# A change to a kernel

A Trainium2 kernel in raw Bass. Each change is traced through the code before it is run; then its result is given, and at the end why.

## The inputs

From the reference program:

~~~python
kernel_name = 'mk_early_fusion_embed_d2_tok_img768_r4_f64e65'
~~~

The reference program's inputs, by name, type and shape:

~~~text
x: float32 [8, 2, 128, 128]
x_txt: int32 [8, 128]
mask_BS_i2_0: int32 [8, 128]
L0_tok_proj_w: float32 [192, 512]
L0_tok_proj_b: float32 [192]
L0_tok_pos_emb: float32 [1, 64, 192]
L0_txt_token_table: float32 [8000, 192]
L0_txt_segm_table: float32 [3, 192]
L0_attn_W_biv: float32 [192, 192]
L0_attn_b_biv: float32 [192]
L0_attn_W_decay: float32 [1, 192]
L0_attn_b_decay: float32 [1]
L0_attn_W_in: float32 [192, 192]
L0_attn_b_in: float32 [192]
L0_ffn_router_w: float32 [192, 8]
L0_ffn_router_b: float32 [8]
L0_ffn_w1: float32 [8, 192, 288]
L0_ffn_b1: float32 [8, 288]
L0_ffn_w2: float32 [8, 288, 192]
L0_ffn_b2: float32 [8, 192]
L1_attn_qkv_w: float32 [576, 192]
L1_attn_proj_w: float32 [192, 192]
L1_attn_proj_b: float32 [192]
L1_ffn_ln_gamma: float32 [192]
L1_ffn_ln_beta: float32 [192]
L1_ffn_router_w: float32 [192, 8]
L1_ffn_w1: float32 [8, 192, 768]
L1_ffn_w2: float32 [8, 768, 192]
~~~

## The kernel

This version passes the check below. Parts that the changes do not touch are left out, as marked.

~~~python
from contextlib import ExitStack
import numpy as np
import concourse.bass as bass
from concourse import mybir
F32 = mybir.dt.float32
BF16 = mybir.dt.bfloat16
I32 = mybir.dt.int32
U32 = mybir.dt.uint32
ALU = mybir.AluOpType
ACT = mybir.ActivationFunctionType
AX = mybir.AxisListType.X
P = 128
B, NPATCH, NTXT, D = 8, 64, 128, 192
T = NPATCH + NTXT
NTOK = B * T
NJ = NTOK // P
NPJ = B * NPATCH // P
KC = 96
NK = D // KC
PD = 512
VOCAB, NSEG = 8000, 3
NB = D // 3
NCH = 4
NE = 8
TOPK = 2
NA = TOPK * NJ
NT = NTOK * TOPK // P + NE - 1
HID0, HID1 = 288, 768
HC0, HC1 = 96, 128
NK3 = D // 64
HALF1 = HID1 // 2
W1R = NK3 * HALF1
NH, HD = 12, 16
ROWS = NTOK + P
NPAD = 8
OROWS = NTOK + NPAD * P
EPS = 1e-5
TCH = 64
NCHUNK = T // TCH
PBLK = (8,) * 7
PAIRS = sum(PBLK)
PAIR0 = T - 2 * PAIRS
RING = 4
NWARM = 12
YRING = 8
SCAT0 = 2 * NA // (2 * YRING)
NV = 2
C1 = 3.140625
C2 = np.pi - C1
MAGIC = 1.5 * 2.0 ** 23
C_ID, C_IOTA, C_MASK = 0, P, 2 * P
KV = KC + KC // HD
C_THR = C_MASK + KV
C_RST = C_THR + NJ
C_TOK = C_RST + NE * NJ
C_PAD = C_TOK + NA
C_PADQ = C_PAD + 1
C_EPS, C_HPI, C_PART, C_MAGIC = C_PADQ + 32, C_PADQ + 33, C_PADQ + 34, C_PADQ + 35
C_EPS2 = C_MAGIC + 2
C_TOK1 = C_EPS2 + 1
C_LAND = C_TOK1 + NA
C_PAD1 = C_LAND + 32
NCON0 = C_PAD1 + 32
C_TRI, C_ONE = NCON0, NCON0 + P
NCONST = NCON0 + 2 * P
LANDED = [16 * (SCAT0 + (i - 1) // YRING + 1) if i else 16
          for i in range(32)]
LAND = (min(LANDED[1:]) - 16, max(LANDED))
WQ = 3 * D + NE + 1
DL = D + NE
WKV = D + DL
def build(nc, x, out):
    ctx = ExitStack()
    with ctx:
        def sb(name, shape, dt=F32):
            return ctx.enter_context(nc.sbuf_tensor(name, shape, dt))
        def sem(name):
            return ctx.enter_context(nc.semaphore(name))
        class Chain:
            def __init__(self, eng, s):
                self.eng, self.sem, self.n = eng, s, 0
            def __call__(self, ins):
                self.n += 1
                ins.then_inc(self.sem, 1)
                self.eng.wait_ge(self.sem, self.n)
        DX = D + 64
        D2 = DX + TOPK
        xd = [nc.dram_tensor(f"xn_rows{l}", [ROWS, w], F32, kind="Internal").ap() for l, w in enumerate((D, D2))]
        ybuf = nc.dram_tensor("expert_rows", [NT * P, D], F32, kind="Internal").ap()
        con = sb("con", [P, NCONST])
        ident = con[:, C_ID:C_ID + P]
        iota = con[:, C_IOTA:C_IOTA + P]
        sinpos = sb("sinpos", [P, D])
        segid = sb("segid", [NSEG, 2])
        bp = sb("bp", [P, 2, D])
        h = sb("h", [P, NJ, D])
        xn = sb("xn", [P, NJ, D])
        a1 = sb("a1", [P, NJ, D])
        xT = sb("xT", [P, NK, NTOK])
        st = sb("st", [P, NJ, 6])
        mv = sb("mv", [P, NJ, 2])
        std = sb("std", [P, NJ])
        rstd = sb("rstd", [P, NJ])
        nmr = sb("nmr", [P, NJ])
        ids = sb("ids", [P, B], I32)
        ids2 = sb("ids2", [P, B], I32)
        segt = sb("segt", [NSEG, D])
        wst = sb("wst", [KC + 1, NK, 4, P])
        rw0 = sb("rw0", [KC + 1, NK, NE])
        rsum = sb("rsum", [P, 2, NE])
        corr = sb("corr", [P, NJ, NE])
        rw1 = sb("rw1", [KC + 1, NK, NE])
        rwg = sb("rwg", [KC, NK, NE])
        z = sb("z", [P, 3, NH])
        gb = sb("gb", [KC, 3, NK])
        sd2 = sb("sd2", [P, 2, NJ])
        rs2 = sb("rs2", [P, 2, NJ])
        nm2 = sb("nm2", [P, 2, NJ])
        onep = sb("onep", [P, NJ])
        lgx = sb("lgx", [P, NJ, NE])
        base = sb("base", [P, NJ, NE])
        gb2 = sb("gb2", [P, 2, NK3])
        prw = sb("prw", [KC + 1, NK, DL])
        lgs = sb("lgs", [P, NJ, NE])
        mx = sb("mx", [P, NJ, 8])
        ix = sb("ix", [P, NJ, 8], U32)
        ex = sb("ex", [P, NJ, NE + 2])
        idxf = sb("idxf", [P, NJ, 2])
        oh = sb("oh", [P, 2, NJ, NE])
# ... lines 130 to 136 left out
        slf = sb("slf", [P, 4, NA])
        sli = sb("sli", [P, 3, NA], I32)
        iotab = sb("iotab", [P, P], BF16)
        colb = sb("colb", [P, NA], BF16)
        tileb = sb("tileb", [P, NA], BF16)
# ... lines 142 to 230 left out
        oneA = reg3[:, 0:NA * P // 2].bitcast(BF16).rearrange("p (a r) -> p a r", a=NA)
# ... lines 232 to 236 left out
        oneT = reg3[:, NA * P // 2:NA * (P + 32) // 2].bitcast(BF16).rearrange("p (a q) -> p a q", a=NA)
        oneB = a1[:, :, :].rearrange("p j n -> p (j n)")[:, 0:NA * NV * 16].bitcast(BF16).rearrange(
            "p (a v q) -> p a v q", a=NA, v=NV)
# ... lines 240 to 246 left out
        ys = a1[:, 0:YRING, :]
        NPAIR = NJ // 2
# ... lines 249 to 268 left out
        xt_psum = sem("xt_psum"); xT_ready = sem("xT_ready")
# ... lines 270 to 286 left out
        scat = [sem(f"scat{s}") for s in range(YRING)]
        tx_mm = sem("tx_mm"); tx_ev = sem("tx_ev"); g1_mm = sem("g1_mm"); act_done = sem("act_done")
        w1r_act = sem("w1r_act"); w2r_act = sem("w2r_act"); w1r_dve = sem("w1r_dve")
        th_mm = sem("th_mm"); th_ev = sem("th_ev"); g2_mm = sem("g2_mm"); y_ev = sem("y_ev")
        y_st = [sem(f"y_st{s}") for s in range(YRING)]
# ... lines 292 to 318 left out
        XT_BASE = {1: 0, 2: NPAIR, 3: NPAIR + 2}
# ... lines 320 to 350 left out
        def theta_of(act, c):
            S = sets[c]
            act.wait_ge(th2_ready, c + 1)
            nc.scalar.activation(S.th[:, 1], S.th[:, 0], ACT.Sqrt, scale=0.25).then_inc(th_ready, 1)
        def root_of(act, c):
            act.wait_ge(twice_ready, 1)
            nc.scalar.activation(sets[c].rd[:, 0], chunk(dec, c), ACT.Sqrt).then_inc(rd_ready, 1)
        def turns_of(act, link, c):
            S = sets[c]
            act.wait_ge(th_ready, c + 1)
            link(nc.scalar.activation(S.yy[:, 0], S.th[:, 1], ACT.Identity, bias=con[:, C_MAGIC:C_MAGIC + 1],
                                      scale=float(1.0 / np.pi)))
            link(nc.scalar.activation(S.yy[:, 0], S.yy[:, 0], ACT.Identity, bias=con[:, C_MAGIC + 1:C_MAGIC + 2]))
            nc.scalar.activation(S.nn[:, 0], S.yy[:, 0], ACT.Copy, scale=-C1)
            nc.scalar.activation(S.nn[:, 1], S.yy[:, 0], ACT.Copy, scale=-C2).then_inc(turns_ready, 1)
        def trig_of(act, link, c):
            sine_of(act, c)
            cosine_of(act, link, c)
        def sine_of(act, c):
            S = sets[c]
            act.wait_ge(y_ready, c + 1)
            nc.scalar.activation(S.trig[:, 0], S.yy[:, 0], ACT.Sin).then_inc(sin_ready, 1)
        def cosine_of(act, link, c):
            S = sets[c]
            link(nc.scalar.activation(S.trig[:, 1], S.yy[:, 0], ACT.Abs))
            nc.scalar.activation(S.trig[:, 2], S.trig[:, 1], ACT.Sin, bias=con[:, C_HPI:C_HPI + 1],
                                 scale=-1.0).then_inc(trig_ready, 1)
        def recip_of(dve, V, link, c):
            S = sets[c]
            dve.wait_ge(th_ready, c + 1)
            link(V.tensor_scalar(S.rk[:, 0], S.th[:, 1], 2.0, 1e-8, ALU.mult, ALU.max))
            V.reciprocal(S.rk[:, 0], S.rk[:, 0]).then_inc(rk_ready, 1)
        def turns(l, i, ring):
            return l * sum(1 for n in range(NT) if n % ring == i % ring) + i // ring
        def wait_results(eng, done):
            for s in range(YRING):
                eng.wait_ge(done[s], 16 * (sum(1 for i in range(NT) if i % YRING == s) + (0 if done is y_st else SCAT0)))
        @block.sync
        def _(sp):
            sp.dma_start(projT, x["projT"].rearrange("(k p) n -> p k n", p=P)).then_inc(ld_patch, 16)
            for q in range(2):
                ts = slice(q * PD // 2, (q + 1) * PD // 2)
                sp.dma_start(patchT[:, :, ts], x["patchT"].rearrange("(k p) t -> p k t", p=P)[:, :, ts]
                             ).then_inc(ld_half[q], 16)
            sp.dma_start(bp[0:NPATCH, 0, :], x["pos"]).then_inc(ld_pos, 16)
            sp.dma_start(bp[NPATCH:P, 0, :], x["pos"]).then_inc(ld_pos, 16)
            sp.dma_start(bp[:, 1, :], x["projb"].partition_broadcast(P)).then_inc(ld_pos, 16)
            sp.dma_start(con[:, 0:NCON0], x["consts"][:, 0:NCON0]).then_inc(ld_con, 16)
            for k in range(NK):
                sp.dma_start(wst[0:KC, k, :, :], x["wst"][k * KC:(k + 1) * KC, :, :]).then_inc(ld_wst, 16)
            sp.dma_start(wst[KC:KC + 1, 1, :, :], x["wst_b"]).then_inc(ld_wst, 16)
            sp.wait_ge(gath[1], 32)
            sp.dma_start(con[:, NCON0:NCONST], x["consts"][:, NCON0:NCONST]).then_inc(ld_con1, 16)
            for k in range(NK):
                rows = slice(k * KC, (k + 1) * KC)
                sp.dma_start(rw0[0:KC, k, :], x["rw0"][rows, :]).then_inc(ld_rt, 16)
                sp.dma_start(rw1[0:KC, k, :], x["rw1"][rows, :]).then_inc(ld_rt, 16)
                sp.dma_start(prw[0:KC, k, 0:D], x["prT"][rows, :]).then_inc(ld_attn, 16)
            sp.dma_start(rw0[KC:KC + 1, 1, :], x["rb0"]).then_inc(ld_rt, 16)
            sp.dma_start(idw, x["idw"].rearrange("p (c w) -> p c w", c=3)).then_inc(ld_idw, 16)
            sp.dma_start(gb[:, :, :], x["gb"]).then_inc(ld_rt, 16)
            sp.dma_start(gb2[:, :, :], x["gb2"]).then_inc(ld_rt, 16)
            sp.dma_start(prw[KC:KC + 1, 1, 0:D], x["prb"]).then_inc(ld_attn, 16)
            sp.wait_ge(xn_ready, NJ)
            sp.wait_ge(zero_ready, 1)
            sp.dma_start(xd[0][NTOK:ROWS, :], zero).then_inc(zero_done, 16)
            sp.dma_start(xd[1][NTOK:ROWS, 0:D], zero).then_inc(zero_done, 16)
            sp.dma_start(xd[1][NTOK:ROWS, D:D2], zero[:, 0:D2 - D]).then_inc(zero_done, 16)
            sp.dma_start(out[NTOK:NTOK + P, :], zero).then_inc(zero_done, 16)
            for e in range(NE):
                sp.dma_start(w1a[0:KC, e, :, :], x["w1a"][e].rearrange("(k p) f -> p k f", p=KC)).then_inc(ld_ffn0, 16)
                sp.dma_start(w2a[0:KC, e, :, :], x["w2a"][e].rearrange("(c p) n -> p c n", p=KC)).then_inc(ld_ffn0, 16)
            sp.dma_start(w1a[KC:KC + 1, :, 1, :], x["b1a"].rearrange("(a e) f -> a e f", a=1)).then_inc(ld_ffn0, 16)
            sp.dma_start(w2a[KC:KC + 1, :, 2, :], x["b2a"].rearrange("(a e) n -> a e n", a=1)).then_inc(ld_ffn0, 16)
            for g in range(3):
                js = slice(4 * g, 4 * g + 4)
                sp.wait_ge(xn_ready, NJ + 4 * g + 4)
                sp.dma_start(tok_rows(xd[0])[:, js, :], xn[:, js, :]).then_inc(xd_written, 16)
            sp.dma_start(qkvw[:, 0, :], x["qkvT"][0:P, :]).then_inc(ld_attn, 16)
            sp.dma_start(qkvw[:, 1, :], x["qkvT"][D - P:D, :]).then_inc(ld_attn, 16)
# ... lines 431 to 446 stand in the diff
            for i0, i1 in ((0, NBP - 1), (NBP - 1, NBP)):
                sp.wait_ge(xn5_ready, 3 * i1)
                of = xn[:, 3 * i0:3 * i1, :].rearrange("p (i v) n -> p i v n", v=3)
                pat = slice(i0, i1)
                for c, n in ((slice(0, D), D), (slice(D, DX), DX - D)):
                    sp.dma_start(tok_rows(xd[1])[:, pat, c], of[:, :, 0, 0:n]).then_inc(xd_written, 16)
                    for a in range(2):
                        sp.dma_start(tok_rows(xd[1])[:, NPJ + 2 * i0 + a:NPJ + 2 * i1:2, c],
                                     of[:, :, 1 + a, 0:n]).then_inc(xd_written, 16)
            sp.wait_ge(gate_ready, 1)
            sp.dma_start(tok_rows(xd[1][:, DX:D2]), gate2[:, :, :]).then_inc(xd_written, 16)
            sp.wait_ge(res_done, NBP)
            sp.dma_start(tok_rows(out), h[:, :, :]).then_inc(stored, 16)
            sp.wait_ge(stored, 32)
            wait_results(sp, scat)
        @block.gpsimd
        def _(pool):
            link = Chain(pool, pool_self)
            nc.gpsimd.memset(warm, 1.0).then_inc(warm_ready, 1)
            nc.gpsimd.memset(zero, 0.0).then_inc(zero_ready, 1)
            link(nc.gpsimd.memset(basew, 0.0))
            pool.wait_ge(ids_ready, 1)
            for b in range(B):
                pool.indirect_dma_start(xn[:, NPJ + b, :], None, x["table"],
                                        bass.IndirectOffsetOnAxis(ap=ids2[:, b:b + 1], axis=0)
                                        ).then_inc(gath[b // 2], 16)
            G = nc.gpsimd
            def angle_left(c):
                S = sets[c]
                pool.wait_ge(turns_ready, c)
                link(G.tensor_tensor(S.nn[:, 0], S.nn[:, 0], S.th[:, 1], ALU.add))
                G.tensor_tensor(S.yy[:, 0], S.nn[:, 0], S.nn[:, 1], ALU.add).then_inc(y_ready, 1)
            def quaternion(c):
                S = sets[c]
                pool.wait_ge(trig_ready, c + 1)
                pool.wait_ge(rd_ready, c + 1)
                G.tensor_tensor(S.fq[:, 1], S.trig[:, 2], S.rd[:, 0], ALU.mult).then_inc(q0_ready, 1)
                link(G.tensor_tensor(S.fq[:, 0], S.trig[:, 0], S.rd[:, 0], ALU.mult))
                pool.wait_ge(rk_ready, c + 1)
                link(G.tensor_tensor(S.fq[:, 0], S.fq[:, 0], S.rk[:, 0], ALU.mult))
                G.tensor_tensor(S.v, chunk(biv, c), S.fq[:, 0:1].to_broadcast(b3), ALU.mult).then_inc(v_ready, 1)
                pool.wait_ge(v_ready, c)
                G.tensor_tensor(S.vv[:, 0:2], S.v[:, 0:2], S.v[:, 1:3], ALU.mult)
                G.tensor_tensor(S.vv[:, 2], S.v[:, 2], S.v[:, 0], ALU.mult).then_inc(vv_ready, 1)
                pool.wait_ge(q0_ready, c)
                G.tensor_tensor(S.qk, S.v, S.fq[:, 1:2].to_broadcast(b3), ALU.mult).then_inc(qk_ready, 1)
            theta2(G, pool, link, 1)
            pool.wait_ge(ev_act, 5)
            late = dec[:, :, NPATCH:T]
            G.tensor_scalar(late, late, 1.0, 0.0, ALU.add, ALU.max).then_inc(twice_ready, 1)
            theta2(G, pool, link, 2)
            angle_left(1)
            quaternion(1)
            angle_left(2)
            pool.wait_ge(rsum_ready, 1)
            pool.wait_ge(std_ready, ln_sem(1, 2))
            t8 = [P, NJ - NPJ, NE]
            link(G.tensor_tensor(lgx[:, NPJ:NJ, :], lgx[:, NPJ:NJ, :], std[:, NPJ:NJ].unsqueeze(2).to_broadcast(t8),
                                 ALU.mult))
            link(G.tensor_tensor(base[:, NPJ:NJ, :], mv[:, NPJ:NJ, 0:1].to_broadcast(t8),
                                 rsum[:, 0:1, :].to_broadcast(t8), ALU.mult))
            two = "p (a t) e -> p a t e"
            G.tensor_tensor(basew[:, :, 0, :].rearrange("p t (a e) -> p a t e", a=2),
                            base[:, NPJ:NJ, :].rearrange(two, a=2), lgx[:, NPJ:NJ, :].rearrange(two, a=2),
                            ALU.add).then_inc(base_ready, 1)
            quaternion(2)
            for b, n in enumerate(PBLK):
                i0 = PAIR0 + 2 * sum(PBLK[:b])
                first, second = Mt[:, i0:i0 + 2 * n:2], Mt[:, i0 + 1:i0 + 2 * n:2]
                pool.wait_ge(m_ready, (i0 + 2 * n - 1) // TCH + 1)
                if b == 0:
                    pool.wait_ge(ev_act, 8)
                if b >= 2:
                    pool.wait_ge(pair_mm, b - 1)
                for k in range(3):
                    for r in range(3):
                        ins = nc.gpsimd.tensor_tensor(term[b % 2][k][:, 0:n, :, r, :],
                                                      second[:, :, :, r, k:k + 1].to_broadcast([P, n, NCH, 4]),
                                                      first[:, :, :, k, :], ALU.mult)
                    ins.then_inc(term_ready, 1)
            for first, end in zip(ODD, ODD[1:]):
                n, i0, i1 = end - first, PAIR0 + 2 * first, PAIR0 + 2 * end
                pool.wait_ge(hist_copied, (i1 - 2 - 1) // SLOTS + 1)
                for r in range(3):
                    ins = G.tensor_tensor(podd[:, 0:n, :, r, :], Mt[:, i0:i1:2, :, r, :], hist[:, i0:i1:2], ALU.mult)
                link(ins)
                link(G.tensor_tensor(podd[:, 0:n, :, :, 0:2], podd[:, 0:n, :, :, 0:2], podd[:, 0:n, :, :, 2:4], ALU.add))
                link(G.tensor_tensor(hist[:, i0 + 1:i1:2, :, 0:3], podd[:, 0:n, :, :, 0], podd[:, 0:n, :, :, 1], ALU.add))
            pool.sem_inc(odd_ready, 1)
            def route_share(l):
                G = nc.gpsimd
                pool.wait_ge(slot_ready, l + 1)
                for a in range(NAACT, NAP[l]):
                    G.tensor_scalar(oneA[:, a, :], iotab[:, :], slf[:, 2, a:a + 1], None,
                                    ALU.is_equal).then_inc(oneP_ready, 1)
            def gather(l, i):
                if i >= RING:
                    pool.wait_ge(tx_ev if l else tx_mm, l * NT + i - RING + 1)
                pool.indirect_dma_start(xs[:, i % RING, 0:(D, D2)[l]], None, xd[l],
                                        bass.IndirectOffsetOnAxis(ap=idxs[:, i:i + 1], axis=0)
                                        ).then_inc(xs_ready[i % RING], 16)
            def rows_written(l):
                pool.wait_ge(xd_written, 16 * (3, 16)[l])
                pool.wait_ge(zero_done, 16 * 4)
                pool.wait_ge(route_done, l + 1)
            def first_dma():
                rows_written(0)
                for i in range(NT):
                    gather(0, i)
            def results_back(n):
                for q in (2 * n, 2 * n + 1):
                    for k, buf in enumerate((xn, a1)):
                        a, g = k * NJ + ORDER[q], 2 * q + k
                        pool.indirect_dma_start(buf[:, q, :], None, ybuf,
                                                bass.IndirectOffsetOnAxis(ap=sli[:, 0, a:a + 1], axis=0)
                                                ).then_inc(scat[g % YRING], 16)
            def second_dma():
                def write(i):
                    pool.wait_ge(y_ev, NT + i + 1)
                    if i == 1:
                        pool.wait_ge(scat[0], 16 * (SCAT0 + 1))
                    if i >= 2:
                        landed = pool.value_load(land[0:1, i:i + 1], min_val=LAND[0], max_val=LAND[1])
                        pool.wait_ge(scat[(i - 1) % YRING], landed)
                        pool.sem_inc(turn_come, 1)
                        pool.wait_ge(scat[(i - 2) % YRING], 16 * (SCAT0 + turns(0, i - 2, YRING) + 1))
                    pool.indirect_dma_start(out, bass.IndirectOffsetOnAxis(ap=idx2[:, i:i + 1], axis=0),
                                            ys[:, i % YRING, :], None, compute_op=ALU.add).then_inc(scat[i % YRING], 16)
                rows_written(1)
                ahead = RING + 2
                for i in range(ahead):
                    gather(1, i)
                pool.wait_ge(stored, 32)
                pool.wait_ge(land_ready, 1)
                for i in range(NT):
                    if i + ahead < NT:
                        gather(1, i + ahead)
                    write(i)
            route_share(0)
            first_dma()
            wait_results(pool, y_st)
            results_back(0)
            link(nc.gpsimd.memset(vb[:, :, KC:KV], 1.0))
# ... lines 590 to 596 stand in the diff
                pool.wait_ge(rstd_ready, ln_sem(4, i))
                link(nc.gpsimd.tensor_scalar(onep[:, c], rs2[:, 0, c], 1.0, None, ALU.add))
                pool.wait_ge(xn5_ready, 3 * i + 3)
                for n, j in enumerate(trio(i)):
                    q = 3 * i + n
                    ins = nc.gpsimd.tensor_scalar(h[:, j, :], h[:, j, :], onep[:, q:q + 1], nm2[:, 0, q:q + 1],
                                                  ALU.mult, ALU.add)
                ins.then_inc(res_done, 1)
            route_share(1)
            second_dma()
        @block.scalar
        def _(act):
            link = Chain(act, act_self)
            act.dma_start(ids[:, :], x["ids"]).then_inc(ld_ids, 16)
            act.dma_start(lab, x["labels"].partition_broadcast(NSEG)).then_inc(ld_lab, 16)
            act.dma_start(segid[:, :], x["consts"][0:NSEG, C_PART:C_PART + 2]).then_inc(ld_segid, 16)
            act.dma_start(segt[:, :], x["segm"]).then_inc(ld_seg, 16)
            act.dma_start(sinpos[:, :], x["sinpos"]).then_inc(ld_sin, 16)
            act.wait_ge(ld_con, 16)
            link(nc.scalar.activation(std[:, 0:1], con[:, C_EPS:C_EPS + 1], ACT.Sqrt))
            def ln_std(n, g):
                m = ln_sem(n, g)
                js = ln_cols(n, g)
                act.wait_ge(var_ready, m)
                if n == 4:
                    nc.scalar.activation(sd2[:, 1, js], mv[:, js, 1], ACT.Sqrt, bias=con[:, C_EPS2:C_EPS2 + 1],
                                         scale=1.0 + EPS)
                nc.scalar.activation(sd2[:, 0, js] if n == 4 else std[:, js], mv[:, js, 1], ACT.Sqrt,
                                     bias=con[:, C_EPS:C_EPS + 1]).then_inc(std_ready, 1)
            def ln_norm(n, g, src):
                act.wait_ge(rstd_ready, ln_sem(n, g))
                if n == 2 and g == 0:
                    for i in range(4):
                        last = nc.scalar.activation(nmr[:, i:i + 1], mv[:, i, 0:1], ACT.Identity, scale=rstd[:, i:i + 1])
                    link(last)
                    link(nc.scalar.activation(nmr[:, 0:4], nmr[:, 0:4], ACT.Copy, scale=-1.0))
                for j, i in zip(GROUPS[n][g], range(NJ)[ln_cols(n, g)]):
                    nc.scalar.activation(xn[:, i, :], src[:, j, :], ACT.Identity,
                                         bias=nmr[:, i:i + 1], scale=rstd[:, i:i + 1]).then_inc(xn_ready, 1)
            ln_std(1, 0)
            ln_norm(1, 0, h)
            def squares_q0(c):
                act.wait_ge(q0_ready, c)
                nc.scalar.activation(sets[c].cs[:, 0], sets[c].fq[:, 1], ACT.Square).then_inc(cs_ready, 1)
            def keep_decay(n, ps, t0, t1):
                act.wait_ge(proj_mm, n)
                nc.scalar.activation(dec[:, :, t0:t1], ps, ACT.Tanh, scale=0.5).then_inc(ev_act, 1)
            def keep_injection(n, cc, ps, t0, t1):
                act.wait_ge(proj_mm, n)
                nc.scalar.activation(Mt[:, t0:t1, :, cc, 3].rearrange("p t a -> p a t"), ps, ACT.Copy).then_inc(ev_act, 1)
            def text(bk):
                return bank[bk][:, :].rearrange("p (a t) -> p a t", a=NCH)
            def text_injection(cc):
                keep_injection(12 + cc, cc, text(INJ_BANK[cc]), NPATCH, T)
            def xt_evac(q):
                act.wait_ge(xt_psum, q + 1)
                col = 256 * (q % NPAIR)
                nc.scalar.activation(xT[0:KC, :, col:col + 256],
                                     bank[q % 2][0:KC, :].rearrange("p (k t) -> p k t", k=NK),
                                     ACT.Copy).then_inc(xT_ready, 1)
            def norm5(i):
                act.wait_ge(rstd_ready, ln_sem(4, i))
                for n, j in enumerate(trio(i)):
                    q = 3 * i + n
                    nc.scalar.activation(xn[:, q, :], h[:, j, :], ACT.Identity, bias=nm2[:, 1, q:q + 1],
                                         scale=rs2[:, 1, q:q + 1]).then_inc(xn5_ready, 1)
            xt_evac(1)
            ln_std(1, 1)
            act.wait_ge(proj_mm, 3)
            squares_of(act, 0)
            ln_norm(1, 1, h)
            xt_evac(2)
            xt_evac(3)
            ln_std(1, 2)
            theta_of(act, 0)
            nc.scalar.activation(scr[:, 0:1], con[:, 0:1], ACT.Silu)
            keep_decay(7, dec0, 0, NPATCH)
            act.wait_ge(ld_con1, 16)
            act.wait_ge(ev_act, 1)
            nc.scalar.activation(setA.rd[:, 0], chunk(dec, 0), ACT.Identity,
# ... lines 677 to 785 left out
            def experts(l, func, hid):
                def nonlin(i, p):
                    act.wait_ge(g1_mm, l * NT + i + 1)
# ... lines 789 to 801 left out
                def copy_w2(i, p, e):
                    if i >= 2:
                        act.wait_ge(g2_mm, l * NT + i - 1)
# ... lines 805 to 817 left out
                for i in range(NT):
                    if l and i + 2 < NT:
                        e = copy_w1(i + 2, i % 2)
                    if i + 1 < NT:
                        nonlin(i + 1, (i + 1) % 2)
                    if l and i + 2 < NT:
# ... lines 824 to 835 left out
            def xt3_evac(q):
                act.wait_ge(xt_psum, XT_BASE[3] + q + 1)
                nc.scalar.activation(xT3[:, q, :], bank[q % 2][:, 0:3 * P], ACT.Copy).then_inc(xT_ready, 1)
# ... lines 839 to 896 left out
        def _(dve):
# ... lines 898 to 936 left out
            def xt_evac_pair(n, q):
                dve.wait_ge(xt_psum, XT_BASE[n] + q + 1)
                V.tensor_copy(xT[0:KC, :, 256 * q:256 * q + 256],
                              bank[q % 2][0:KC, :].rearrange("p (k t) -> p k t", k=NK)).then_inc(xT_ready, 1)
# ... lines 941 to 972 left out
            V.tensor_copy(colb[:, :], con[:, C_TOK:C_TOK + NA])
# ... lines 974 to 1086 left out
            def route(l):
# ... lines 1088 to 1168 left out
                bq = [P, NA, 32]
# ... lines 1170 to 1174 left out
                for a in range(NAP[l], NA):
# ... lines 1176 to 1207 left out
            def experts(l, hid, hc):
                nhc = hid // hc
                def evac_x(i, p):
                    dve.wait_ge(tx_mm, l * NT + i + 1)
# ... lines 1212 to 1230 left out
                def evac_h(i, p):
                    dve.wait_ge(th_mm, l * NT + i + 1)
                    V.tensor_copy(hTs[0:hc, p, 0:nhc * P], bank[4 + p][0:hc, 0:nhc * P]).then_inc(th_ev, 1)
                def evac_y(i):
                    s = i % YRING
                    dve.wait_ge(g2_mm, l * NT + i + 1)
                    if i >= YRING:
                        dve.wait_ge((y_st, scat)[l][s], 16 * (turns(0, i, YRING) + l * SCAT0))
                    if l == 0:
                        V.tensor_copy(ys[:, s, :], bank[6 + i % 2][:, 0:D]).then_inc(y_ev, 1)
                    else:
                        y0, y1 = (bank[b][:, 0:D] for b in Y_BANKS[i == NT - 1])
                        link(V.tensor_scalar(ys[:, s, :], y0, gs[:, i:i + 1], None, ALU.mult))
                        V.scalar_tensor_tensor(out=ys[:, s, :], in0=y1, scalar=gs[:, i:i + 1],
                                               in1=ys[:, s, :], op0=ALU.mult, op1=ALU.add).then_inc(y_ev, 1)
# ... lines 1246 to 1251 left out
                if l == 0:
                    evac_x(2, 0)
                    for i in range(NT):
                        if i + 3 < NT:
# ... lines 1256 to 1259 left out
                    evac_y(NT - 1)
                    return
                for i in range(NT):
                    if i + 2 < NT:
# ... lines 1264 to 1279 left out
            V.tensor_copy(colb[:, :], con[:, C_TOK1:C_TOK1 + NA])
# ... lines 1281 to 1284 left out
            def rows_back(n):
                for g in range(4 * n, 4 * n + 4):
                    dve.wait_ge(scat[g % YRING], 16 * (g // YRING + 1))
# ... lines 1288 to 1434 left out
        def _(pe):
# ... lines 1436 to 1468 left out
            def t_pair(n, q):
                m = XT_BASE[n]
# ... lines 1471 to 1476 left out
                if m + q >= 2:
                    pe.wait_ge(xT_ready, m + q - 1)
# ... lines 1479 to 1483 left out
            def logits():
                pe.wait_ge(pair_ready, len(PBLK))
                pe.wait_ge(xT_ready, XT_BASE[2] + 2)
# ... lines 1487 to 1491 left out
            def ranks(l):
# ... lines 1493 to 1500 left out
                order = [*range(NAACT, NAP[l]), *range(half), *range(NAP[l], NA), *range(half, NAACT)]
                keep_busy((16, 14)[l], 2)
                pe.wait_ge(oneB_ready, l + 1)
                for n, a in enumerate(order):
# ... lines 1505 to 1508 left out
                    else:
                        pe.wait_ge(one_ready, l * (NA - NAP[0]) + a - NAP[l] + 1)
                    ins = MM(bank[6][:, 0:NV * 32], oneA[:, a, :],
                             oneB[:, a, 0:NV, :].rearrange("p v q -> p (v q)"),
                             start=(n == 0), stop=(n == NA - 1))
                ins.then_inc(inv_mm, 1)
                keep_busy((24, 16)[l], 7)
            def experts(l, hid, hc, w1, w2, biased):
# ... lines 1517 to 1522 left out
                def t_x(i):
# ... lines 1524 to 1529 left out
                    else:
                        if i >= 2:
                            pe.wait_ge(tx_ev, NT + (i if i > 2 else 1))
# ... lines 1533 to 1541 left out
                def g1(i, p, e):
                    pe.wait_ge(tx_ev, l * NT + i + 1)
# ... lines 1544 to 1562 left out
                def t_h(i, p):
                    pe.wait_ge(act_done, l * NT + i + 1)
# ... lines 1565 to 1567 left out
                def g2(i, p, e):
                    if l == 0:
                        pe.wait_ge(th_ev, i + 1)
                    else:
                        pe.wait_ge(act_done, NT + i + 1)
                        pe.wait_ge(w2r_act, i + 1)
                    if l:
                        if i < NT - 1:
                            pe.wait_ge(y_ev, NT + i)
                    elif i >= 2:
                        pe.wait_ge(y_ev, i - 1)
                    for c in range(nhc):
# ... lines 1580 to 1585 left out
                        for a in range(2):
                            rs = slice(64 * a, 64 * a + 64)
                            ins = MM(bank[Y_BANKS[i == NT - 1][a]][:, 0:D], hT2[rs, p, c * P:(c + 1) * P],
# ... lines 1589 to 1594 left out
                if l == 0:
# ... lines 1596 to 1601 left out
                    for i in range(NT):
                        if i + 2 < NT:
                            e.append(expert_of(i + 2))
                        if i + 3 < NT:
                            t_x(i + 3)
                        t_h(i, i % 2)
                        if i + 2 < NT:
# ... lines 1609 to 1611 left out
                    g2(NT - 1, (NT - 1) % 2, e[NT - 1])
# ... lines 1613 to 1616 left out
                for i in range(NT):
                    if i + 2 < NT:
                        t_x(i + 2)
                    if i + 1 < NT:
# ... lines 1621 to 1637 left out
            pe.wait_ge(xT_ready, 2)
# ... lines 1639 to 1653 left out
            pe.wait_ge(xT_ready, NPAIR)
# ... lines 1655 to 1735 left out
            pe.wait_ge(xT_ready, XT_BASE[2] + 2)
# ... lines 1737 to 1772 left out
            pe.wait_ge(scat[3], 16)
            keep_busy(12, 6)
            def rows_t(n, attended):
                pe.wait_ge(xn_ready, 2 * NJ + 2 * n + 2)
                pe.wait_ge(xT_ready, XT_BASE[3] + n - 1)
# ... lines 1778 to 1783 left out
            def kv_mms(n):
                pe.wait_ge(xT_ready, XT_BASE[3] + n + 1)
# ... lines 1786 to 1858 left out
            def t_att(i):
                pe.wait_ge(att_ready, 2 * i + 2)
                pe.wait_ge(xT_ready, XT_BASE[3] + min(NPAIR, 4 + 2 * i))
# ... lines 1862 to 1919 left out
def constants():
# ... lines 1921 to 1931 left out
    c[:, C_TOK:C_TOK + NA] = P * np.arange(NA)[None, :]
# ... lines 1933 to 1943 left out
    c[:, C_TOK1:C_TOK1 + NA] = P * np.concatenate([order, NJ + order])[None, :]
# ... lines 1945 to 1986 left out
    be = a["L1_ffn_ln_beta"].reshape(NK, KC).T
# ... lines 1988 to 2004 left out
~~~

## The check

Each version is built for the chip and then run in the instruction-level simulator with its race detector on. The run must end, and the outputs must be finite and agree with the reference within bounds. A version can fail by a data race, a semaphore race, a deadlock, NaN or inf, wrong values, a read of memory that it has not written, or a refusal by the build. The simulator fills memory that was never written with NaN and refuses most reads of bytes that still belong to an earlier tile. The race detector takes semaphore waits and drains, with what follows from them, as order. Queue order serves between TensorE's matmuls and transposes, except in the row-tile case below; on another engine it does not order a compute instruction's write after an earlier compute instruction's read, whatever the distance. It also counts as data races, when nothing orders them, two engines on one PSUM bank and 32-partition quadrant, reads included; two matmuls from different row tiles of one tiling mode into one bank and quadrant; and two Pool instructions in which different Q7 cores both read or both write the same 16 partitions, the cores being counted from each operand's start partition. A wait on an engine's compute instruction covers its earlier compute instructions. Most reads of SBUF or PSUM bytes last written under another tensor's name are refused, padding included.

## Change 1, to the kernel above

~~~diff
--- before.py
+++ after.py
@@ -431,16 +431,18 @@
             sp.dma_start(qkvw[0:64, 2, :], x["qkvT"][P:D, :]).then_inc(ld_attn, 16)
             sp.dma_start(qkvw[64:P, 2, :], x["qkvT"][0:64, :]).then_inc(ld_attn, 16)
             sp.dma_start(prn, x["prN"].rearrange("(k p) n -> p k n", p=KC)).then_inc(ld_attn, 16)
-            for i in range(NT):
-                sp.wait_ge(y_ev, i + 1)
-                sp.dma_start(ybuf[i * P:(i + 1) * P, :], ys[:, i % YRING, :]).then_inc(y_st[i % YRING], 16)
-            for e in range(NE):
+            def load_expert(e):
                 part = w1b[:, e, :].rearrange("p (k f) -> p k f", k=NK3)
                 src = x["w1b"][e].rearrange("(k p) f -> p k f", p=64)
                 sp.dma_start(part[0:64], src[:, :, 0:HALF1]).then_inc(ld_ffn1, 16)
                 sp.dma_start(part[64:P, 0:2], src[:, 1:3, HALF1:HID1]).then_inc(ld_ffn1, 16)
                 sp.dma_start(part[64:P, 2:3], src[:, 0:1, HALF1:HID1]).then_inc(ld_ffn1, 16)
                 sp.dma_start(w2b[:, e, :, :], x["w2b"][e].rearrange("(c p) n -> p c n", p=HC1)).then_inc(ld_ffn1, 16)
+            for i in range(NT):
+                sp.wait_ge(y_ev, i + 1)
+                sp.dma_start(ybuf[i * P:(i + 1) * P, :], ys[:, i % YRING, :]).then_inc(y_st[i % YRING], 16)
+                if 3 <= i < 27 and i % 3 == 0:
+                    load_expert(i // 3 - 1)
             sp.wait_ge(zero_done, 16 * 4)
             sp.dma_start(out[NTOK + P:OROWS, :].rearrange("(g p) n -> g p n", p=P),
                          xd[1][NTOK:ROWS, 0:D].unsqueeze(0).to_broadcast([NPAD - 1, P, D])).then_inc(stored, 16)
@@ -590,7 +592,6 @@
             results_back(1)
             nc.gpsimd.memset(attT[KC:KC + 1, 1, :], 1.0).then_inc(att_ones, 1)
             for n in range(2, NPAIR):
-                pool.wait_ge(xT_ready, XT_BASE[3] + n - 1)
                 results_back(n)
             for i in range(NBP):
                 c = slice(3 * i, 3 * i + 3)
~~~

### Trace

1. Hunk 1 (sync queue): the `for e in range(NE)` loads become `load_expert(e)`, called inside the `ybuf` store loop when `3 <= i < 27 and i % 3 == 0`. It touches `w1b`, `w2b`, `ld_ffn1`, `y_ev` and `y_st`. Hunk 2 (Pool queue): `pool.wait_ge(xT_ready, XT_BASE[3] + n - 1)` before `results_back(n)`, n = 2..5, is removed. It touches `xn`, `a1`, `ybuf` and `scat`.

2. Count of loads. NT = 1536*2/128 + 7 = 31. Trips i = 3, 6, ..., 24 give e = 0, 1, ..., 7, and i = 27 is excluded. Eight calls with four DMAs each give 32 increments of 16, as before and in the same expert order. No `ld_ffn1` threshold can change its total, so this count agrees.

3. Does the earlier load write bytes in use? Previously expert 0 loaded after `wait_ge(y_ev, 31)`; now it loads after `wait_ge(y_ev, 4)`. By then the layer 0 routing and the recurrence before it have finished, while `w1a`, `w2a`, `hTs`, `xs` and `ys` remain live. The declarations of `w1b` and `w2b` are left out, so an overlap with live layer 0 buffers cannot be shown or excluded. No fault is drawn from this hunk.

4. Could the sync queue stall? `load_expert` contains no wait. Store i still waits only for `y_ev` i+1, and `evac_y` for i >= 8 waits for `y_st[s]` at 16*(i//8). The added DMAs are not waited on there. No cycle appears.

5. The removed wait, semaphore side. `results_back(n)` runs q = 2n, 2n+1 and k = 0, 1 with g = 2q + k, so g = 4n..4n+3, each incrementing `scat[g % YRING]` by 16. With YRING = 8, n = 0 uses scat 0-3 (g 0-3), n = 1 uses scat 4-7 (g 4-7), n = 2 uses scat 0-3 again (g 8-11), n = 3 uses 4-7, n = 4 uses 0-3 (g 16-19), and n = 5 uses 4-7 (g 20-23).

6. Who waits? `rows_back(n)` on Vector has `dve.wait_ge(scat[g % YRING], 16 * (g // YRING + 1))`. For g = 0 that is `scat[0] >= 16`, for g = 8 it is 32, for g = 16 it is 48. PE also has `pe.wait_ge(scat[3], 16)`.

7. What kept g = 8 from being issued before g = 0 had been consumed? XT_BASE[3] = NPAIR + 2 = 8. At n = 2 the removed line waited for `xT_ready` 9: the first evacuated pair of the third transpose series. `rows_t(0)` on PE waits for `xn_ready`, which is 2*NJ + 2, so pair 0 has been normalised from the rows that came back. The chain from n = 2 to `rows_back(0)` was therefore closed by that line; at n = 5 it waited for 12, the pair n = 3. The distance of two groups exactly matches the reuse of four semaphores out of eight.

8. Does another line give the same order? Between the calls Pool runs `wait_results(pool, y_st)` before n = 0, the linked memset of `vb`, and the memset of `attT`. None waits for `scat` or for anything after `rows_back(0)`. In the loop n = 2..5 only `results_back(n)` is left. All 24 gathers can be in flight together.

9. Does the one SWDGE queue order the completions? The Trainium skill's DMA page says that each of up to 16 engines posts its own +1, and that two DMAs in flight sharing one semaphore let a wait for 16 pass before the first has fully landed. It also says that DMAs through one queue are not ordered in completion. So `scat[0] >= 16` can be met by a mix of g = 0 and g = 8 increments, and rows of `xn[:, 0, :]` may be read before they land.

10. Memory side of the same gathers. `xn[:, q]` and `a1[:, q]` are distinct slices for each q. The `ys` ring in `a1[:, 0:8]` is drained by `wait_results(pool, y_st)` for slots 0-7, and slots 8-11 are outside `ys`. The removed wait is not needed to free those ring slots. The wrong read comes from the ambiguous count rather than from a reused slot.

11. Later use of `scat`: layer 1 thresholds start from SCAT0 = 48//16 = 3 turns, and each semaphore still gets three increments of 16 from the gathers. The totals hold; only the intermediate waits at 16 and 32 lose their meaning.

12. Weighing. Hunk 1 remains uncertain only through hidden declarations. Hunk 2 leaves the waits on `scat[0..7]` at 16 and 32 open to increments of two or three unordered gathers, and no printed line closes this. The expected first failure is a semaphore race on `scat`, with a data race on the gathered rows as its consequence.

Verdict before the run: it fails with a semaphore race (chance of passing: 5 in 100).

### Result

The version failed with a semaphore race.

~~~text
SemaphoreRace: Pool (I-585) increments semaphore 202:scat0 from 16 to 32 and is not ordered after DVE (I-4231)'s wait for it >= 16, which can be met by Pool (I-558) (incremented it to 16) and also by this update: on hardware the wait may pass after either.
~~~

## Trying a fix

Steps 5 to 9 found it: Pool's I-585 is the g = 8 gather of `results_back(2)`, lifting `scat0` to 32. DVE's I-4231 is `rows_back(0)` waiting for 16, meant for I-558, g = 0. Only the removed `xT_ready` wait ordered them; `results_back(n)` needs it for every n from 2.

~~~diff
--- before.py
+++ after.py
@@ -593,4 +593,5 @@
             nc.gpsimd.memset(attT[KC:KC + 1, 1, :], 1.0).then_inc(att_ones, 1)
             for n in range(2, NPAIR):
+                pool.wait_ge(xT_ready, XT_BASE[3] + n - 1)
                 results_back(n)
             for i in range(NBP):
~~~

With `xT_ready` at 8 + n - 1, pair n - 2 has been read back, normalised and transposed before its four semaphores are used again, as in the passing kernel. The expert loads stay inside the store loop and keep their total of 32. The remaining risk is that left-out declarations place `w1b` or `w2b` over bytes layer 0 still uses; no such race came first in the failed run, which favours a pass. Chance of passing: 85 in 100.

The patched version passed the check.

The pass confirms that ordering the reuse of `scat` closes the race. The patch puts the removed line back exactly as it was, so the patched version is the first kernel with hunk 1 alone, and the moved expert loads passed by themselves; the patched version was not run on a chip. The patch cures the fault with more order than needed. "`results_back(n)` needs it for every n from 2" is too strong: each reuse needs the earlier gather's full count, not an evacuated pair. All of the second hunk is given up. A wait by Pool on the reused `scat` semaphores for the earlier gathers' full counts would order each reuse without waiting for `xT_ready`.

## Why change 1 failed

A wait for a DMA's count is safe from a later DMA's increment only when that increment is ordered after the wait, or after the increments that the wait counted. That is the rule of semaphore waits. It matters for two DMAs on one semaphore because each DMA engine posts its own +1, so increments of both can make up the count of 16. Before the change the wait on `xT_ready` gave the first of these orders. A chip can be harmed: the Trainium skill's DMA page reports stale data seen on trn2 when two DMAs in flight shared one semaphore. That harm in this kernel is not run.

The trace in hindsight. The forecast of a semaphore race was right. Steps 7 to 9 decided it, and they hold: no other printed line orders g = 8 after g = 0, and one queue gives no completion order. Recounted, NT = 31, eight expert loads, thresholds 9 and 12, and three increments per semaphore all hold. Step 3 left open an overlap of `w1b` and `w2b` with live buffers. The patched version keeps the moved `load_expert` calls and passes, so the check settles that doubt for the simulator. Step 10, that the `ys` ring does not need the removed wait, was not tested by the patched version, because it has that wait again.

To carry over. When a wait is removed before DMAs that reuse a ring of semaphores, check that each reuse is still ordered after the earlier DMA's full count, since the queue does not order completions. A wait on a different semaphore may have been the only line that did so.
